# A change to a kernel

A Trainium2 kernel in raw Bass. Each change is traced through the code before it is run; then its result is given, and at the end why.

## The inputs

From the reference program:

~~~python
kernel_name = 'mk_gps_d1_gnn_r8_de25e9'
~~~

The reference program's inputs, by name, type and shape:

~~~text
x: float32 [2500, 256]
src: int32 [80000]
dst: int32 [80000]
L0_gnn_W_l: float32 [256, 256]
L0_gnn_W_r: float32 [256, 256]
L0_gnn_att: float32 [4, 64]
L0_gnn_bias: float32 [256]
L0_gnn_gamma: float32 [256]
L0_gnn_beta: float32 [256]
L0_mix_W_qk: float32 [2, 256, 256]
L0_mix_b_qk: float32 [2, 256]
L0_mix_W_v: float32 [256, 256]
L0_mix_b_v: float32 [256]
L0_mix_gamma: float32 [256]
L0_mix_beta: float32 [256]
L0_ffn_gate_w: float32 [256, 8]
L0_ffn_gate_b: float32 [8]
L0_ffn_w1: float32 [8, 256, 1024]
L0_ffn_b1: float32 [8, 1024]
L0_ffn_w2: float32 [8, 1024, 256]
L0_ffn_b2: float32 [8, 256]
~~~

## The kernel

This version passes the check below. Parts that the changes do not touch are left out, as marked.

~~~python
from contextlib import ExitStack
import concourse.bass as bass
from concourse import mybir
F32 = mybir.dt.float32
BF16 = mybir.dt.bfloat16
I32 = mybir.dt.int32
I16 = mybir.dt.int16
U32 = mybir.dt.uint32
ALU = mybir.AluOpType
ACT = mybir.ActivationFunctionType
AX = mybir.AxisListType
P = 128
NODES, DIM = 2500, 256
HEADS, HEAD = 4, 64
EDGES = 80000
TILES = -(-NODES // P)
# ... lines 17 to 20 left out
PASSES = -(-NODES // SPAN)
SUBS = GROUPS + PASSES
G = 4
QUADS = SUBS // G
RUN = 8
SUBS_RUN = RUN * G
RUNS = QUADS // RUN
RING = 2 * RUN
TURNS = QUADS // RING
CHUNKS = -(-SUBS // P)
SUBS_PAD = CHUNKS * P
QUAD_EDGES = G * P
ROW = DIM + HEADS
ROW3 = 3 * DIM
# ... lines 35 to 39 left out
assert GROUPS * P == EDGES and QUADS * G == SUBS and RUNS * RUN == QUADS and TURNS * RING == QUADS
BIG = 1e30
EXPERTS, FF = 8, 1024
CAP = -(-5 * NODES // (4 * EXPERTS))
FCH = FF // P
CT = -(-CAP // 4)
CTS = [CT, CT, CT, CAP - 3 * CT]
# ... lines 47 to 53 stand in the diff
def settle(eng, m):
    eng.sem_inc(m.met, 1)
class Chain:
    def __init__(self, eng, sem, base):
        self.eng, self.sem, self.base, self.n = eng, sem, base, 0
    def step(self, ins, settled=None):
# ... lines 60 to 62 left out
        if settled:
            settle(self.eng, settled)
# ... lines 65 to 68 left out
def sem_set(nc, ctx, prefix, names):
    sems = {}
    for name in names.split():
        if name[-1] == "*":
            sems[name[:-1]] = [semaphore(nc, ctx, f"{prefix}_{name[:-1]}{i}") for i in range(2)]
        else:
            sems[name] = semaphore(nc, ctx, f"{prefix}_{name}")
    return sems
def semaphore(nc, ctx, name):
    if isinstance(ctx, list):
        ctx.append(nc.alloc_semaphore(name=name))
        return ctx[-1]
    return ctx.enter_context(nc.semaphore(name))
# ... lines 82 to 85 left out
def memory(nc, ctx):
    m = Memory()
    def sb(name, shape, dt=F32):
        return ctx.enter_context(nc.sbuf_tensor(name, shape, dt))
    def dram(name, shape, dt=F32):
        return nc.dram_tensor(name, shape, dt, kind="Internal").ap()
# ... lines 92 to 107 left out
    m.links = sb("links", [1, 4, SUBS_PAD], BF16)
    m.keep = sb("keep_cols", [P, QUADS])
    m.final = sb("final_rows", [P, TILES], I32)
    m.bank = [ctx.enter_context(nc.psum_tensor(f"bank{i}", [P, 512], F32)) for i in range(8)]
# ... lines 112 to 116 left out
    m.constants = ctx.enter_context(nc.semaphore("constants"))
    m.prepared = ctx.enter_context(nc.semaphore("prepared"))
    m.weights_in = [ctx.enter_context(nc.semaphore(f"weights_in{q}")) for q in range(2)]
    m.met = ctx.enter_context(nc.semaphore("met"))
    m.loaded = [ctx.enter_context(nc.semaphore(f"att_loaded{r}")) for r in range(4)]
    m.gathered = [ctx.enter_context(nc.semaphore(f"att_gathered{r}")) for r in range(RING)]
    m.shifted = ctx.enter_context(nc.semaphore("lam_shifted"))
    m.d_xl = dram("d_xl", (PAD, ROW))
    m.d_xr = dram("d_xr", (PAD, ROW3), BF16)
# ... lines 126 to 132 stand in the diff
        return ctx.enter_context(nc.sbuf_tensor(name, shape, dt))
# ... lines 134 to 141 stand in the diff
    m.key_max = sb("lambda_key_max", [P, DIM])[:, :]
    m.drow = sb("e_drow", [P, 4, QUAD_EDGES], BF16)
    m.xr = sb("e_xr", [P, 4, ROW3], BF16)
    m.used = [0, 0]
def ring_view(m, half, partitions, *shape, dt=F32):
# ... lines 147 to 149 left out
    at = m.used[half]
    m.used[half] += n
    assert m.used[half] <= EARLY * G * ROW
    flat = m.ring[:, half * EARLY * G:(half + 1) * EARLY * G, :].rearrange("p n c -> p (n c)")
    view = flat[0:partitions, at:at + n]
# ... lines 155 to 162 stand in the diff
    m.w1 = sb("w1_rows", [P, 2, 2, FF])
    m.w2 = sb("w2_rows", [P, 2, FCH, DIM])
    m.b1 = sb("b1_cols", [P, 2, FCH])
    m.b2 = sb("b2_cols", [P, 2, 2])
def rstd_pool(pool, out, var, halves):
    return pool.tensor_tensor(out, var, halves, ALU.pow)
def survey(nc, ctx, m, a):
    sb = lambda name, shape, dt=F32: ctx.enter_context(nc.sbuf_tensor(name, shape, dt))
    s = sem_set(nc, m.front, "sur", "ends att blank ones ident tri ids iotas later zeros half var rstd xn aug chain "
# ... lines 172 to 180 stand in the diff
    eids = sb("p_eids", [P, EXPERTS], I32)
    att_raw = sb("p_att_raw", [P, DIM])
    att_lin = sb("p_att_lin", [P, DIM])
    wa = sb("p_wa", [P, 2, DIM])
    w_l = sb("p_w_l", [P, 2, ROW])
# ... lines 186 to 201 left out
    passed = sb("n_passed", [PASSES, 2, SUBS_PAD], BF16)
# ... lines 203 to 230 left out
    links = sb("n_links", [P, 4, CHUNKS])
    links_t = sb("n_links_t", [4 * CHUNKS, P], BF16)
# ... lines 233 to 237 left out
    own = sb("n_own", [P, TILES])
    st = sb("a_st", [P, 2, 4, 6])
    mv = sb("a_mv", [P, TILES, 2])
    ve = sb("a_ve", [P, TILES])
    rs = sb("a_rs", [P, TILES])
# ... lines 243 to 249 stand in the diff
    ps_rk = [m.bank[0], m.bank[1], m.bank[2], m.bank[3]]
    ps_ends = [m.bank[4], m.bank[5]]
    ps_turn = [m.bank[4], m.bank[5]]
    ps_walk = m.bank[6][:, 256:256 + 3 * CHUNKS].rearrange("p (c k) -> p c k", k=3)
    ps_shift = m.bank[6][:, 320:320 + 2 * CHUNKS].rearrange("p (k c) -> p k c", k=2)
# ... lines 255 to 262 left out
    def by_sub(column):
        return column.unsqueeze(2).to_broadcast([P, CHUNKS, P])
    with nc.Block() as block:
        @block.sync
        def _(sp):
# ... lines 268 to 282 left out
            sp.wait_ge(s["blank"], 1)
# ... lines 284 to 286 left out
            for h in range(2):
                for i, vec in ((3, a.b_qk[1, :]), (0, a.mix_gamma), (1, a.mix_beta), (2, a.b_qk[0, :])):
                    sp.dma_start(m.cols[:, h, i:i + 1], vec[h * P:h * P + P].unsqueeze(1)).then_inc(m.constants, 16)
            sp.dma_start(m.bk_row[:, :], a.b_qk[1, :].unsqueeze(0)).then_inc(m.constants, 16)
            sp.dma_start(m.bv[:, :], a.b_v.partition_broadcast(P)).then_inc(m.constants, 16)
            for t, vec in ((m.bias, a.bias), (m.gamma, a.gamma), (m.beta, a.beta)):
                sp.dma_start(t[:, :], vec.partition_broadcast(P)).then_inc(m.constants, 16)
            for h in range(2):
                sp.dma_start(m.gate_w[:, h, :], a.gate_w[h * P:h * P + P, :]).then_inc(m.constants, 16)
# ... lines 296 to 315 stand in the diff
                if n == 14:
                    sp.wait_ge(s["tables"], 2)
                    sp.dma_start(m.d_rows.rearrange("(c p) e -> p c e", p=P), rows[:, :, :]).then_inc(s["stored"], 16)
            sp.wait_ge(s["tables"], 3)
            sp.dma_start(m.links[0:1, :, :].rearrange("o k (c p) -> o (k c) p", p=P), links_t[:, :]).then_inc(s["stored"], 16)
            sp.wait_ge(s["base"], 1)
            for r in range(4):
                sp.wait_ge(stored_r[r], 16)
            sp.wait_ge(s["stored"], 32)
            settle(sp, m)
            for k in range(4):
# ... lines 327 to 337 stand in the diff
                cols = slice(4 * b, 4 * b + 4)
                pool.wait_ge(s["var"], b + 1)
                rstd_pool(pool, rs[:, cols], ve[:, cols], neghalf[:, :]).then_inc(s["rstd"], 1)
            def edges_of(table, out, chunks, landed):
                for c in chunks:
                    pool.indirect_dma_start(out[:, c, :], None, table.rearrange("(g e) -> g e", e=P),
                                            bass.IndirectOffsetOnAxis(ap=row_of[:, c:c + 1], axis=0)).then_inc(landed, 16)
            def first_rows():
                pool.wait_ge(s["taken"], 2)
                for r in range(4):
                    pool.wait_ge(stored_l[r], 16 * FOURS)
                settle(pool, m)
                for i in range(EARLY * G):
                    pool.indirect_dma_start(m.ring[:, i, :], None, m.d_xl, bass.IndirectOffsetOnAxis(
                        ap=m.idx[:, i:i + 1], axis=0)).then_inc(m.gathered[i // G], 16)
            pool.memset(m.ones[:, :], 1.0).then_inc(s["ones"], 1)
            pool.memset(m.ident[:, :], 0.0).then_inc(s["ones"], 1)
            pool.memset(m.x[:, TILES - 1, :], 0.0).then_inc(s["blank"], 1)
# ... lines 356 to 369 left out
            pool.memset(m.keep[:, :], 1.0).then_inc(s["zeros"], 1)
# ... lines 371 to 375 left out
            pool.memset(held[:, :, :], 0.0).then_inc(s["zeros"], 1)
            pool.memset(join[:, :], 0.0).then_inc(s["zeros"], 1)
            roots(1)
            pool.wait_ge(s["places"], 1)
            edges_of(a.src, src_i, range(0, 3), s["fetched"])
            roots(2)
            edges_of(a.src, src_i, range(3, CHUNKS), s["fetched"])
            edges_of(a.dst, dst_i, range(0, 2), s["gathered"])
            roots(3)
            edges_of(a.dst, dst_i, range(2, CHUNKS), s["gathered"])
            roots(4)
# ... lines 387 to 393 stand in the diff
            ch = Chain(dve, s["chain"], 0)
            def variances(b):
                tiles = range(4 * b, 4 * b + 4)
                dve.wait_ge(fill[b], 16 if b < FOURS - 1 else 32)
                for n in tiles:
                    dve.bn_stats(st[:, b % 2, n % 4, :], m.x[:, n, :]).then_inc(s["norm"], 1)
                for n in tiles:
                    dve.wait_ge(s["norm"], 8 * b + n % 4 + 1)
                    dve.bn_aggr(mv[:, n, :], st[:, b % 2, n % 4, :]).then_inc(s["norm"], 1)
                dve.wait_ge(s["norm"], 8 * b + 8)
                dve.tensor_scalar(ve[:, 4 * b:4 * b + 4], mv[:, 4 * b:4 * b + 4, 1], LN_EPS, None, ALU.add).then_inc(s["var"], 1)
            def normals(b):
                dve.wait_ge(s["rstd"], b + 1)
                for n in range(4 * b, 4 * b + 4):
                    dve.tensor_scalar(m.xn[:, n, 0:DIM], m.x[:, n, :], mv[:, n, 0:1], rs[:, n:n + 1],
                                      ALU.subtract, ALU.mult).then_inc(s["xn"], 1)
            def remainder(n):
# ... lines 411 to 420 stand in the diff
                dve.wait_ge(s["keys"], n + 1)
                if n == 0:
                    dve.tensor_copy(m.key_max[:, :], m.keys[:, 0, :]).then_inc(s["peak"], 1)
                else:
                    dve.wait_ge(s["peak"], n)
                    dve.tensor_tensor(m.key_max[0:valid, :], m.key_max[0:valid, :], m.keys[0:valid, n, :], ALU.max).then_inc(s["peak"], 1)
            def passes():
                dve.wait_ge(s["iotas"], 3)
                dve.tensor_copy(number[:, :], number_i[:, :]).then_inc(s["chain"], 1)
                dve.tensor_scalar(limit[:, :], number_i[:, :], float(SPAN), None, ALU.mult).then_inc(s["chain"], 1)
                dve.tensor_scalar(hit[:, :, :], turn_i[:, :, :], 0.0, None, ALU.is_equal).then_inc(s["chain"], 1)
                dve.tensor_copy(m.lane[:, :], ids[:, 0:1, 0]).then_inc(s["chain"], 1)
                dve.wait_ge(s["ends"], 16)
                dve.tensor_copy(ends[:, :], ends_i[:, :]).then_inc(s["chain"], 1)
                dve.wait_ge(s["chain"], 4)
                dve.tensor_reduce(turn[:, :], hit[:, :, :], AX.X, ALU.add).then_inc(s["chain"], 1)
                dve.tensor_scalar(quadrant[:, :], m.lane[:, :], float(SPAN), None, ALU.is_ge).then_inc(s["chain"], 1)
                dve.wait_ge(s["chain"], 7)
                dve.tensor_copy(lanes[:, :, :], turn[:, :].unsqueeze(2).to_broadcast([PASSES, G, SPAN])).then_inc(s["chain"], 1)
                dve.tensor_copy(pair[:, 1:2], turn[:, 0:1]).then_inc(s["pair"], 1)
                ch.n = 8
            def score_weights():
                dve.wait_ge(s["att"], 16)
                dve.tensor_scalar(att_lin[:, :], att_raw[:, :], 0.2, None, ALU.mult).then_inc(s["scaled"], 1)
                dve.wait_ge(weights[0], 32)
                dve.wait_ge(s["scaled"], 1)
                for h in range(2):
                    dve.tensor_tensor(wa[:, h, :], w_l[:, h, 0:DIM], att_lin[:, :], ALU.mult).then_inc(s["wa"], 1)
                for h in range(2):
                    dve.wait_ge(s["wa"], h + 1)
                    dve.tensor_reduce(w_l[:, h, DIM:ROW], wa[:, h, :].rearrange("p (h c) -> p h c", h=HEADS), AX.X, ALU.add).then_inc(s["aug"], 1)
            def first_subs():
                dve.wait_ge(s["endsps"], 1)
# ... lines 454 to 463 left out
                dve.tensor_scalar(passed[:, 0, :], sub_i[:, :], first_at[:, 0:1], None, ALU.is_ge).then_inc(s["passed"], 1)
                dve.tensor_scalar(passed[:, 1, :], quad_i[:, :], first_at[:, 0:1], None, ALU.is_ge).then_inc(s["passed"], 1)
            def places():
                dve.wait_ge(s["walkps"], 1)
# ... lines 468 to 470 left out
                dve.tensor_scalar(row_of[:, :], place[:, :], float(GROUPS - 1), None, ALU.min).then_inc(s["places"], 1)
            def held_lanes():
                dve.wait_ge(s["walkps"], 2)
                dve.tensor_scalar(m.base[:, :], ps_base, float(LAST_BASE), None, ALU.min).then_inc(s["base"], 1)
                ch.step(dve.tensor_copy(held_at[:, :], ps_held))
                dve.wait_ge(s["zeros"], 1)
                dve.tensor_tensor(m.keep[:, 1:QUADS], held_at[:, 1:QUADS], held_at[:, 0:QUADS - 1], ALU.is_equal)
                ch.step(dve.tensor_scalar(upto[:, :], tile_i[:, :], quadrant[:, 0:1], None, ALU.add))
            def count_quads(b):
                for n in range(4 * b, 4 * b + 4):
                    if n >= 4:
                        dve.wait_ge(s["wa"], 2 + n - 3)
                    dve.tensor_scalar(junk2[:, n % 4, :], held_at[:, :], upto[:, n:n + 1], 0.0, ALU.is_le, ALU.add,
                                      accum_out=times[:, n:n + 1]).then_inc(s["wa"], 1)
            def final_rows():
                dve.tensor_scalar(own[:, :], m.lane[:, 0:1].to_broadcast([P, TILES]), float(-P), None, ALU.add).then_inc(s["wa"], 1)
                dve.wait_ge(s["wa"], 2 + TILES + 1)
                dve.scalar_tensor_tensor(out=m.final[:, :], in0=times[:, :], scalar=float(P), in1=own[:, :],
                                         op0=ALU.mult, op1=ALU.add)
                dve.tensor_scalar(start[:, 0, :], walk[:, 0, :], float(SPAN), None, ALU.mult).then_inc(s["chain"], 1)
                dve.tensor_scalar(start[:, 1, :], walk[:, 2, :], float(LAST_BASE), float(SPAN), ALU.min, ALU.mult).then_inc(s["chain"], 1)
                dve.tensor_scalar(start[:, 2, :], walk[:, 1, :], float(-P), 1.0, ALU.mult, ALU.add).then_inc(s["chain"], 1)
                ch.n += 3
            def fixed_rows():
# ... lines 495 to 498 left out
                dve.tensor_copy(m.tile_ids[:, :, :], ids[:, :, :]).then_inc(s["fixed"], 1)
                dve.tensor_scalar(up[:, :], diag_i[:, :], 1.0, None, ALU.is_equal).then_inc(s["shifts"], 1)
                dve.tensor_scalar(up_first[:, :], diag_i[:, :], float(1 - P), None, ALU.is_equal).then_inc(s["shifts"], 1)
                dve.tensor_scalar(down[:, :], diag_i[:, :], -1.0, None, ALU.is_equal).then_inc(s["shifts"], 1)
                dve.tensor_scalar(down_last[:, :], diag_i[:, :], float(P - 1), None, ALU.is_equal).then_inc(s["shifts"], 1)
                dve.tensor_scalar(inner[:, :], end_i[:, :], 0.0, None, ALU.not_equal).then_inc(s["fixed"], 1)
                dve.wait_ge(s["fixed"], 2)
                dve.tensor_reduce(inner1[:, :], inner[:, :], AX.X, ALU.min).then_inc(s["fixed"], 1)
                dve.tensor_scalar(m.xn[:, :, DIM], m.tile_ids[:, :, 0], float(NODES), None, ALU.is_lt)
            def edge_rows():
                dve.wait_ge(s["gathered"], 16 * CHUNKS)
                dve.wait_ge(s["zeros"], 3)
                dve.wait_ge(s["chain"], ch.n)
                ch.step(dve.tensor_copy(dst[:, :, :], dst_i[:, :, :]))
                dve.tensor_copy(held[:, 0, 1:CHUNKS + 1], dst[:, :, P - 1]).then_inc(s["links"], 1)
                dve.tensor_copy(held[:, 1, 1:CHUNKS + 1], walk[:, 0, :]).then_inc(s["links"], 1)
            def source_rows():
                dve.wait_ge(s["fetched"], 16 * CHUNKS)
                dve.tensor_copy(src[:, :, :], src_i[:, :, :]).then_inc(s["turned"], 1)
            def span_offsets():
                dve.tensor_tensor(rel[:, :, :], dst[:, :, :], by_sub(start[:, 0, :]), ALU.subtract).then_inc(s["chain"], 1)
                dve.tensor_tensor(cyc[:, :, :], dst[:, :, :], by_sub(start[:, 2, :]), ALU.add).then_inc(s["chain"], 1)
# ... lines 521 to 527 left out
            def cyclic_lanes():
                dve.wait_ge(s["chain"], ch.n)
                dve.tensor_tensor(cyc[:, :, :], cyc[:, :, :], inside[:, :, :], ALU.mult).then_inc(s["turned"], 1)
                dve.tensor_tensor(rel[:, :, :], dst[:, :, :], by_sub(start[:, 1, :]), ALU.subtract).then_inc(s["chain"], 1)
                ch.n += 1
            def window_offsets():
                dve.wait_ge(s["chain"], ch.n)
                dve.tensor_scalar(rel16[:, :, :], rel[:, :, :], -1.0, float(P), ALU.max, ALU.min).then_inc(s["tables"], 1)
                dve.wait_ge(s["zeros"], 4)
                dve.tensor_tensor(rows[:, :, 1:P], dst[:, :, 1:P], dst[:, :, 0:P - 1], ALU.not_equal).then_inc(s["chain"], 1)
                ch.n += 1
            def joins():
                dve.wait_ge(s["shiftps"], 1)
                dve.tensor_tensor(single[:, :], dst[:, :, 0], dst[:, :, P - 1], ALU.is_equal).then_inc(s["chain"], 1)
                dve.tensor_tensor(same[:, 0, :], ps_shift[:, 0, :], dst[:, :, 0], ALU.is_equal).then_inc(s["chain"], 1)
                dve.tensor_tensor(same[:, 1, :], ps_shift[:, 1, :], walk[:, 0, :], ALU.is_equal).then_inc(s["chain"], 1)
                ch.n += 3
                dve.wait_ge(s["chain"], ch.n)
                dve.tensor_tensor(join[:, 0:CHUNKS], same[:, 0, :], same[:, 1, :], ALU.mult).then_inc(s["links"], 1)
                dve.tensor_scalar(rows[:, :, 1:P], rows[:, :, 1:P], -BIG, None, ALU.mult).then_inc(s["chain"], 1)
                ch.n += 1
            def step_ends(chunks):
# ... lines 550 to 552 left out
                if chunks[-1] == CHUNKS - 1:
                    last.then_inc(s["tables"], 1)
            def sources():
                dve.wait_ge(s["turnps"], 1)
                dve.tensor_copy(m.idx[:, 0:half], ps_turn[0][:, :]).then_inc(s["taken"], 1)
                dve.tensor_copy(m.idx[:, half:SUBS_PAD], ps_turn[1][:, 0:SUBS_PAD - half]).then_inc(s["taken"], 1)
# ... lines 559 to 562 left out
                dve.tensor_tensor(links[:, 0, :], single[:, :], join[:, 0:CHUNKS], ALU.mult).then_inc(s["chain"], 1)
                dve.tensor_copy(links[:, 1, :], join[:, 0:CHUNKS]).then_inc(s["chain"], 1)
                ch.n += 2
                ch.step(dve.tensor_scalar(goes_on[:, :], ps_next, inner1[:, 0:1], None, ALU.mult))
                dve.tensor_tensor(links[:, 2, :], single[:, :], goes_on[:, :], ALU.mult).then_inc(s["chain"], 1)
                dve.tensor_copy(links[:, 3, :], goes_on[:, :]).then_inc(s["chain"], 1)
                ch.n += 2
                dve.wait_ge(s["chain"], ch.n)
                dve.tensor_scalar(links[:, :, :], links[:, :, :], -1.0, BIG, ALU.add, ALU.mult).then_inc(s["links"], 1)
# ... lines 572 to 576 left out
                dve.tensor_copy(links_t[:, :], ps_links).then_inc(s["tables"], 1)
# ... lines 578 to 639 left out
        def _(pe):
            def end_rows():
# ... lines 642 to 644 left out
                pe.matmul(ps_ends[1][0:PASSES, 0:GROUPS - half], m.ones[0:1, 0:PASSES], ends[:, half:GROUPS], start=True, stop=True).then_inc(s["endsps"], 1)
            def walks():
                pe.wait_ge(s["passed"], 2)
# ... lines 648 to 652 left out
                last.then_inc(s["walkps"], 1)
                pe.wait_ge(s["chain"], 8)
                pe.matmul(ps_base, pair[:, 0:1], passed[:, 0, 0:SUBS:G], start=True, stop=True)
                pe.matmul(ps_held, lanes[:, :, :].rearrange("p q l -> p (q l)"), passed[:, 0, G - 1:SUBS:G], start=True, stop=True).then_inc(s["walkps"], 1)
            def shifts():
                pe.wait_ge(s["links"], 2)
                pe.wait_ge(s["shifts"], 4)
# ... lines 660 to 662 left out
                last.then_inc(s["shiftps"], 1)
            def turn_sources():
                pe.wait_ge(s["turned"], 1)
                for c in range(CHUNKS):
                    last = pe.transpose(ps_turn[c // 4][:, c % 4 * P:c % 4 * P + P], src[:, c, :], m.ident[:, :])
                last.then_inc(s["turnps"], 1)
            def turn_lanes():
                pe.wait_ge(s["turned"], 2)
                pe.wait_ge(s["taken"], 2)
                for c in range(CHUNKS):
                    last = pe.transpose(ps_turn[c // 4][:, c % 4 * P:c % 4 * P + P], cyc[:, c, :], m.ident[:, :])
                last.then_inc(s["turnps"], 1)
            def next_joins():
                pe.wait_ge(s["links"], 3)
                pe.matmul(ps_next, down[:, :], join[:, 0:CHUNKS], start=True, stop=False)
                pe.matmul(ps_next, down_last[:, :], join[:, 1:CHUNKS + 1], start=False, stop=True).then_inc(s["shiftps"], 1)
            def turn_links():
                pe.wait_ge(s["links"], 4)
                pe.transpose(ps_links, links[:, :, :].rearrange("p k c -> p (k c)"), m.ident[:, :]).then_inc(s["linksps"], 1)
# ... lines 682 to 695 left out
            def right_product(n):
# ... lines 697 to 699 left out
                if n >= 4:
                    pe.wait_ge(s["rest"], n - 3)
# ... lines 702 to 732 left out
            for n in range(TILES):
                right_product(n)
                if n == 6:
                    shifts()
# ... lines 737 to 743 left out
        @block.scalar
        def _(act):
            def rows_turned(n):
                act.wait_ge(s["xtps"], n + 1)
                act.copy(m.xnt[:, n, :], ps_x[n % 2][:, 0:DIM]).then_inc(s["xt"], 1)
# ... lines 749 to 760 stand in the diff
                    act.wait_ge(stored_l[n % 4], n // 4 * 16)
                act.copy(xl[:, n % 4, :], ps_l[n % 2][:, 0:ROW]).then_inc(s["xl"], 1)
                act.wait_ge(s["xl"], n + 1)
                settle(act, m)
                act.dma_start(m.d_xl[n * P:n * P + P, :], xl[:, n % 4, :]).then_inc(stored_l[n % 4], 16)
# ... lines 766 to 776 left out
WEIGH_LAG = RUN + 3
# ... lines 778 to 781 left out
class Quad:
    def __init__(self, turn, slot):
        self.turn, self.slot = turn + slot // RING, slot % RING
        self.k = self.turn * RING + self.slot
        self.at = self.slot % RUN
        self.run = self.turn * 2 + self.slot // RUN
    def ago(self, n):
        return Quad(self.turn, self.slot - n)
    def of(self, n):
        return self.turn * (RING // n) + self.slot // n
    def known(self):
        return isinstance(self.k, int)
    def since(self, first):
        return not self.known() or self.k >= first
    def exists(self):
        return not self.known() or 0 <= self.k < QUADS
def over_quads(eng, body, behind=0):
    for slot in range(RING):
        body(Quad(0, slot))
    with eng.Fori(1, TURNS - 1) as turn:
        for slot in range(RING):
            body(Quad(turn, slot))
    for slot in range(RING + behind):
        body(Quad(TURNS - 1, slot))
# ... lines 806 to 812 stand in the diff
    xl = m.ring
    drow, xr = m.drow, m.xr
    sel = sb("e_sel", [P, 2, QUAD_EDGES], BF16)
    edge = sb("e_edge", [P, 2, G, DIM])
# ... lines 817 to 838 left out
    lam = sb("l_lam", [P, 2, DIM])
# ... lines 840 to 846 left out
    ctxt, ctx_turned = m.ctxt, m.w_q
# ... lines 848 to 851 left out
    FOURS = TILES // 4
# ... lines 853 to 863 left out
    def spread_link(kind, o):
        row = m.links[0:1, kind, bass.ds(o.run * SUBS_RUN, SUBS_RUN)]
        return row.unsqueeze(1).to_broadcast([1, HEADS, SUBS_RUN])
    with nc.Block() as block:
        @block.sync
        def _(sp):
            def load(q):
                r = q.slot % 4
                if q.since(4):
                    sp.wait_ge(s["sel"], q.k - 3)
                    sp.wait_ge(s["edges"], q.k - 3)
                    settle(sp, m)
                base = sp.value_load(m.base[0:1, bass.ds(q.k, 1)], min_val=0, max_val=LAST_BASE)
                sp.dma_start(drow[:, r, :], m.d_rel[bass.ds(q.k * G, G), :].rearrange("g e -> (g e)").partition_broadcast(P)).then_inc(loaded[r], 16)
                sp.dma_start(xr[:, r, :], m.d_xr[bass.ds(base * SPAN, P), :]).then_inc(loaded[r], 16)
            def load_rows(q):
                p = q.slot // RUN
                if q.since(2 * RUN):
                    sp.wait_ge(s["tops"], q.run - 1)
                    settle(sp, m)
                subs = bass.ds(q.run * SUBS_RUN, SUBS_RUN)
                sp.dma_start(rows[:, p, :], m.d_rows[subs, :].unsqueeze(0).to_broadcast([HEADS, SUBS_RUN, ROWS])).then_inc(s["rows"][p], 16)
            def store(q):
                r = q.slot % 4
                sp.wait_ge(s["acc"], q.k + 1)
                settle(sp, m)
                sp.dma_start(m.d_hist[bass.ds(q.k * P, P), :], flat(acc[:, r, :, :])).then_inc(stored[r], 16)
            def reload(b):
                tiles = slice(4 * b, min(4 * b + 4, TILES - 1))
                if b == 0:
                    sp.wait_ge(sl["ctxps"], 1)
# ... lines 895 to 911 stand in the diff
        def _(pool):
            def quad(q):
                p = q.slot // RUN
                if q.at == 0 and not q.known():
                    pool.wait_ge(s["idx"], q.run - 1)
                if q.known() and q.k < EARLY:
# ... lines 918 to 920 left out
                settle(pool, m)
                for g in range(G):
                    at = q.at * G + g
                    column = m.idx[:, q.k * G + g:q.k * G + g + 1] if q.known() else idx[p][:, at:at + 1]
                    pool.indirect_dma_start(xl[:, q.slot * G + g, :], None, m.d_xl, bass.IndirectOffsetOnAxis(
                        ap=column, axis=0)).then_inc(gathered[q.slot], 16)
                if q.known() and q.k == RING - 1:
                    pool.wait_ge(sl["var"], 2)
                    rstd_pool(pool, rs[:, :], ve[:, :], neghalf[:, :]).then_inc(sl["rstd"], 1)
            over_quads(pool, quad)
            pool.wait_ge(sl["mix"], 2)
            pool.tensor_tensor(m.b_mix[:, :], m.b_mix[:, :], m.beta[:, :], ALU.add).then_inc(sl["rowed"], 1)
            pool.wait_ge(sl["rowed"], 1)
            pool.wait_ge(sl["x"], 16 * (FOURS + 1))
            for b in range(FOURS):
                four = m.x[:, 4 * b:4 * b + 4, :]
                pool.tensor_tensor(four, four, m.b_mix[:, :].unsqueeze(1).to_broadcast([P, 4, DIM]), ALU.add)
        @block.vector
        def _(dve):
            dve.tensor_copy(att_relu, m.att_relu[:, :]).then_inc(s["fixed"], 1)
            dve.tensor_copy(lane_up, m.lane_up[:, :]).then_inc(s["fixed"], 1)
# ... lines 942 to 945 left out
            dve.memset(neghalf[:, :], -0.5).then_inc(sl["var"], 1)
            dve.wait_ge(s["init"], 4)
            dve.wait_ge(s["fixed"], 2)
            lamed = Chain(dve, sl["chain"], 0)
            def keys_less(b):
# ... lines 951 to 953 left out
                less = dve.tensor_tensor(keys, keys, ps_shift.unsqueeze(1).to_broadcast([P, 4, DIM]), ALU.add)
                if b < FOURS - 1:
                    less.then_inc(sl["less"], 1)
                else:
                    lamed.step(less)
                    dve.tensor_scalar(m.keys[:, TILES - 1, :], m.keys[:, TILES - 1, :], 0.0, None, ALU.min).then_inc(sl["less"], 1)
            def lambda_rows():
# ... lines 961 to 966 stand in the diff
                    lamed.step(dve.bn_stats(st[:, half, :], lam[:, half, :]), settled=m)
                    lamed.step(dve.bn_aggr(mv[:, half, :], st[:, half, :]))
                dve.tensor_scalar(ve[:, :], mv[:, :, 1], LN_EPS, None, ALU.add).then_inc(sl["var"], 1)
            def lambda_normal():
                dve.wait_ge(sl["rstd"], 1)
                lamed.step(dve.tensor_tensor(sc[:, :], rs[:, :], m.cols[:, :, 0], ALU.mult))
                for half in range(2):
                    lamed.step(dve.tensor_scalar(lam[:, half, :], lam[:, half, :], mv[:, half, 0:1], sc[:, half:half + 1],
                                                 ALU.subtract, ALU.mult))
                    dve.tensor_scalar(lam[:, half, :], lam[:, half, :], m.cols[:, half, 1:2], None, ALU.add).then_inc(sl["bn"], 1)
            def select(q):
                r, b = q.slot % 4, q.slot % 2
                dve.wait_ge(loaded[r], (q.of(4) + 1) * 32)
# ... lines 980 to 982 left out
            def sum_edges(q):
                b = q.slot % 2
                dve.wait_ge(s["edges"], q.k + 1)
                dve.wait_ge(gathered[q.slot], (q.turn + 1) * 64)
# ... lines 987 to 990 left out
            def relus(q):
                b = q.slot % 2
                dve.scalar_tensor_tensor(out=edge[:, b, 0:2, :], in0=ps_edge[b][0][:, :].rearrange("p (g c) -> p g c", g=2), scalar=0.0,
                                         in1=m.att_relu[:, :].unsqueeze(1).to_broadcast([P, 2, DIM]),
                                         op0=ALU.max, op1=ALU.mult).then_inc(s["relu"], 1)
                dve.wait_ge(s["summed"], q.k + 1)
                dve.scalar_tensor_tensor(out=edge[:, b, 2:4, :], in0=edge[:, b, 2:4, :], scalar=0.0,
                                         in1=att_relu.unsqueeze(1).to_broadcast([P, 2, DIM]),
                                         op0=ALU.max, op1=ALU.mult).then_inc(s["relu"], 1)
            def scores(q):
                b, p = q.slot % 2, q.slot // RUN
                dve.wait_ge(s["relu"], 2 * q.k + 2)
                dve.tensor_reduce(score[:, p, :, q.at * G:q.at * G + G].rearrange("p h g -> p g h"),
                                  edge[:, b, :, :].rearrange("p g (h c) -> p g h c", h=HEADS), AX.X, ALU.add).then_inc(s["score"], 1)
            def spread(q):
# ... lines 1006 to 1008 left out
                dve.tensor_tensor(selt[:, b, :, :], lane_up.unsqueeze(1).to_broadcast([P, G, P]),
                                  m.cyclic[:, bass.ds(q.k * G, G)].unsqueeze(2).to_broadcast([P, G, P]),
                                  ALU.is_equal).then_inc(s["selt"], 1)
            def add_sums(q):
# ... lines 1013 to 1019 left out
                if q.since(4):
                    dve.wait_ge(stored[r], q.of(4) * 16)
                dve.scalar_tensor_tensor(out=flat(acc[:, r, :, :]), in0=flat(before), scalar=m.keep[:, bass.ds(q.k, 1)],
                                         in1=ps_agg[q.slot % 2], op0=ALU.mult, op1=ALU.add).then_inc(s["acc"], 1)
            def share_weights(q):
                b = q.slot % 2
                dve.wait_ge(s["ex"], q.k + 1)
                dve.tensor_tensor(prod[:, b, 2:4, :, 0:HEAD], xl[:, q.slot * G + 2:q.slot * G + 4, 0:DIM].rearrange("p g (h c) -> p g h c", h=HEADS),
                                  prod[:, b, 2:4, :, HEAD:HCOLS].to_broadcast([P, 2, HEADS, HEAD]), ALU.mult).then_inc(s["shares"], 1)
            def linear(o):
                p = o.slot // RUN
                dve.wait_ge(s["score"], o.k + RUN)
                dve.tensor_tensor(score[:, p, :, :], score[:, p, :, :],
                                  xl[:, p * SUBS_RUN:(p + 1) * SUBS_RUN, DIM:ROW].rearrange("p i h -> p h i"), ALU.add).then_inc(s["lin"], 1)
            def scan_on(o):
                p = o.slot // RUN
                dve.wait_ge(s["turned"], o.run + 1)
# ... lines 1037 to 1047 left out
            def chain_on(o):
                p = o.slot // RUN
                dve.wait_ge(s["heads"], 2 * o.run + 2)
                dve.wait_ge(s["links"], 2 * o.run + 2)
# ... lines 1052 to 1061 left out
            def first_gap(o):
                dve.wait_ge(s["carried"], 2 * o.run + 2)
                dve.tensor_tensor(drop[:, :], carried[:, 0, :, 0], bwd[:, 0:P:SUBS_RUN], ALU.subtract).then_inc(s["drop"], 1)
# ... lines 1065 to 1079 left out
            def less_tops(o):
                p = o.slot // RUN
                dve.wait_ge(s["topped"], o.run + 1)
                dve.tensor_tensor(flat(diff[:, p, :, :]), flat(score[:, p, :, :]), ps_turn, ALU.subtract).then_inc(s["diff"], 1)
# ... lines 1084 to 1092 left out
            def quad(q):
# ... lines 1094 to 1096 left out
                at = q.at if closing else None
# ... lines 1098 to 1148 left out
        def _(pe):
# ... lines 1150 to 1251 left out
            def quad(q):
                o = q.ago(RUN + q.at)
                at = q.at if o.exists() and q.since(RUN) else None
# ... lines 1255 to 1286 left out
        def _(act):
# ... lines 1288 to 1308 left out
            def links(o):
# ... lines 1310 to 1343 left out
def node_update(nc, ctx, m, a):
    sb = lambda name, shape, dt=F32: ctx.enter_context(nc.sbuf_tensor(name, shape, dt))
    s = sem_set(nc, m.sems, "upd", "init row den share out neg_part low_e mixps hid joined stats1 aggr1 var1 rstd1 turned x1 stats2 aggr2 var2 rstd2 shift norm normps normt logits gex gexed oh posps gate_chain packed placed kept scattered")
    fetched = [m.sems.enter_context(nc.semaphore(f"upd_fetched{b}")) for b in range(TILES // 4)]
    bias, gamma, gate_w, gate_b = m.bias, m.gamma, m.gate_w, m.gate_b
    FOURS = TILES // 4
# ... lines 1350 to 1372 left out
    which = sb("u_which", [P, TILES])
    hot = sb("u_hot", [P, TILES, EXPERTS])
    before = sb("u_before", [P, TILES + 1, EXPERTS])
# ... lines 1376 to 1378 left out
    at = sb("u_at", [P, TILES])
# ... lines 1380 to 1388 left out
    def mix(n):
        return ps_mix[n // 4 % 2][n % 4 // 2][:, n % 2 * DIM:n % 2 * DIM + DIM]
    with nc.Block() as block:
# ... lines 1392 to 1474 left out
        def _(dve):
# ... lines 1476 to 1505 left out
            def places(b):
# ... lines 1507 to 1569 left out
            def shifts(b):
# ... lines 1571 to 1641 left out
def experts(nc, ctx, m, a):
    sb = lambda name, shape, dt=F32: ctx.enter_context(nc.sbuf_tensor(name, shape, dt))
# ... lines 1644 to 1659 left out
    with nc.Block() as block:
        @block.sync
        def _(sp):
            def load_rows(e):
                if e >= 4:
                    sp.wait_ge(s["out"], (e - 3) * 2)
                for j in range(4):
                    lo = e * CAP + j * CT
# ... lines 1668 to 1678 left out
        def _(pool):
# ... lines 1680 to 1682 left out
            for e in range(EXPERTS):
                q = e % 2
                pool.wait_ge(s["index"], 2 * e + 2)
                for j, n in enumerate(CTS):
                    if j % 2 == 0:
                        pool.wait_ge(s["out"], 2 * e + j // 2 + 1)
                    pool.indirect_dma_start(a.out, bass.IndirectOffsetOnAxis(ap=index[0:n, q, j:j + 1], axis=0), out[0:n, q, j, :], None,
                                            bounds_check=NODES - 1, oob_is_err=False).then_inc(s["stored"][q], 16)
        @block.tensor
        def _(pe):
# ... lines 1693 to 1731 left out
            pe.wait_ge(s["blank"], 1)
# ... lines 1733 to 1742 left out
        def _(act):
            def keep_rows(e):
                for half in range(2):
                    act.wait_ge(s["rowst"], e * 2 + 1 + half)
                    act.copy(rowst[:, e % 2, half, :], m.bank[half][:, 0:CAP]).then_inc(s["rowsb"], 1)
# ... lines 1748 to 1762 left out
        def _(dve):
            def tokens(e):
                q = e % 2
                dve.wait_ge(landed[e % 4], (e // 4 + 1) * 64)
                if e >= 2:
                    dve.wait_ge(s["stored"][q], e // 2 * 64)
# ... lines 1769 to 1773 left out
            def results(e, i):
# ... lines 1775 to 1779 left out
                dve.tensor_tensor(one, m.bank[6 + i][0:CT, :].rearrange("p (j c) -> p j c", j=2),
                                  rows[e % 4][0:CT, two, DIM + 1:DIM + 2].to_broadcast([CT, 2, DIM]), ALU.mult).then_inc(s["shared"], 1)
# ... lines 1782 to 1786 left out
                settle(dve, m)
                for p in range(3):
                    dve.copy_predicated(one, flaw[:, p, :, :], subst[0:CT, p, :, :]).then_inc(s["mended"], 1)
                    dve.wait_ge(s["mended"], 3 * k + p + 1)
                    if p < 2:
                        settle(dve, m)
                if e >= 2:
                    dve.wait_ge(s["stored"][q], e // 2 * 64)
                dve.tensor_tensor(out[0:CT, q, two, :], one, rows[e % 4][0:CT, two, HEAD_COLS:PACK], ALU.add).then_inc(s["out"], 1)
            dve.wait_ge(s["blank"], 4)
# ... lines 1797 to 1806 left out
def graph_block(nc, x, src, dst, W_l, W_r, att, bias, gamma, beta, W_qk, b_qk, W_v, b_v, mix_gamma, mix_beta,
# ... lines 1808 to 1811 left out
    a.W_qk, a.b_qk, a.W_v, a.b_v, a.mix_gamma, a.mix_beta = W_qk, b_qk, W_v, b_v, mix_gamma, mix_beta
    a.gate_w, a.gate_b, a.w1, a.b1, a.w2, a.b2 = gate_w, gate_b, w1, b1, w2, b2
    with ExitStack() as whole:
        m = memory(nc, whole)
        m.sems = whole
# ... lines 1817 to 1823 stand in the diff
            nc.all_engine_barrier()
            with ExitStack() as buffers:
                attend(nc, buffers, m, a)
        with ExitStack() as back:
            back_memory(nc, back, m)
            for stage in (node_update, experts):
                with ExitStack() as buffers:
                    stage(nc, buffers, m, a)
def kernel(**inputs):
# ... lines 1833 to 1838 left out
    for name in _INS:
        a = _np.ascontiguousarray(inputs[name])
        arrays[f"in_{name}_dram"] = a
        args.append(nc.dram_tensor(f"in_{name}_dram", a.shape, _mybir.dt.from_np(a.dtype), kind="ExternalInput").ap())
    args.append(nc.dram_tensor("out_0_dram", (NODES, DIM), F32, kind="ExternalOutput").ap())
# ... lines 1844 to 1846 left out
~~~

## The check

Each version is built for the chip and then run in the instruction-level simulator with its race detector on. The run must end, and the outputs must be finite and agree with the reference within bounds. A version can fail by a data race, a semaphore race, a deadlock, NaN or inf, wrong values, a read of memory that it has not written, or a refusal by the build. The simulator fills memory that was never written with NaN and refuses most reads of bytes that still belong to an earlier tile.

## Change 1, to the kernel above

~~~diff
--- before.py
+++ after.py
@@ -47,7 +47,8 @@
 TRASH = EXPERTS * CAP
 HEAD_COLS = DIM + 4
 PACK = HEAD_COLS + DIM
-ZERO_ROWS = 4
+BLANKS = 2 * (TURNS - 2)
+BLANK = -(-(TRASH + 1) // (2 * BLANKS)) * 2
 EARLY = RING // 2
 LN_EPS = 1e-5
 CONSTANTS = 20 * 16
@@ -126,7 +127,7 @@
     m.d_rel = dram("d_rel", (SUBS_PAD, P), BF16)
     m.d_rows = dram("d_rows", (SUBS_PAD, ROWS))
     m.d_hist = dram("d_hist", (QUADS * P, ACC))
-    m.d_in = dram("d_in", (TRASH + ZERO_ROWS, PACK))
+    m.d_in = dram("d_in", (BLANK * BLANKS, PACK))
     return m
 def shared_memory(nc, ctx, m):
     def sb(name, shape, dt=F32):
@@ -134,8 +135,10 @@
     m.ring = sb("gathered_rows", [P, RING * G, ROW])
     m.cols = sb("lambda_cols", [P, 2, 4])
     m.keys = m.x
-    m.w_q = sb("lambda_w_q", [P, 2, DIM])[:, :, :]
-    m.w_v = sb("lambda_w_v", [P, 2, DIM])[:, :, :]
+    lambda_w = sb("lambda_w", [P, 4, DIM])
+    m.w_q = lambda_w[:, 0:2, :]
+    m.w_v = lambda_w[:, 2:4, :]
+    m.blank = lambda_w[:, :, :].rearrange("p k d -> p (k d)")[0:BLANK // 2, 0:PACK]
     m.ctxt = sb("lambda_ctxt", [P, 2, DIM + 1])[:, :, :]
     m.bv = sb("lambda_bv", [P, DIM])[:, :]
     m.bk_row = sb("lambda_bk_row", [1, DIM])[:, :]
@@ -155,8 +158,6 @@
     if dt == I32:
         view = view.bitcast(I32)
     return view if len(shape) == 1 else view.rearrange("p (a b) -> p a b", a=shape[0])
-def front_memory(nc, ctx, m):
-    m.zero = ctx.enter_context(nc.sbuf_tensor("zero", [P, ZERO_ROWS, PACK], F32))
 def back_memory(nc, ctx, m):
     def sb(name, shape, dt=F32):
         return ctx.enter_context(nc.sbuf_tensor(name, shape, dt))
@@ -172,9 +173,10 @@
                 "wa scaled norm fixed endsps passed walkps places shifts gathered fetched links shiftps turned turnps taken linksps tables stored "
                 "xtps xt right left hi keys rest mid xr xl peak base pair maxps peaks top topps bottom")
     FOURS = TILES // 4
+    RIGHTS = 8
     fill = [semaphore(nc, m.front, f"sur_fill{b}") for b in range(FOURS)]
     weights = [semaphore(nc, m.front, f"sur_weights{k}") for k in range(2)]
-    stored_r = [semaphore(nc, m.front, f"sur_stored_r{r}") for r in range(4)]
+    stored_r = [semaphore(nc, m.front, f"sur_stored_r{r}") for r in range(RIGHTS)]
     stored_l = [semaphore(nc, m.front, f"sur_stored_l{r}") for r in range(4)]
     lane = sb("p_lane", [P, P], I32)
     ids = sb("p_ids", [P, TILES, 2], I32)
@@ -243,7 +245,7 @@
     neghalf = sb("a_neghalf", [P, 4])
     rest = sb("a_rest", [P, 2, DIM])
     xl = sb("a_xl", [P, 4, ROW])
-    xr3 = sb("a_xr3", [P, 4, ROW3], BF16)
+    xr3 = sb("a_xr3", [P, RIGHTS, ROW3], BF16)
     mx = sb("l_mx", [P, 2])
     ps_x = [m.bank[0], m.bank[1]]
     ps_l = [m.bank[2], m.bank[3]]
@@ -296,20 +298,10 @@
                 sp.dma_start(m.w_q[:, h, :], a.W_qk[0, h * P:h * P + P, :]).then_inc(m.constants, 16)
                 sp.dma_start(m.w_v[:, h, :], a.W_v[h * P:h * P + P, :]).then_inc(m.constants, 16)
             sp.dma_start(m.gate_b[:, :], a.gate_b.partition_broadcast(P)).then_inc(m.constants, 16)
-            blank = TRASH + ZERO_ROWS
-            m.zero_stored = 16 * -(-blank // (P * ZERO_ROWS))
-            def blank_slots(lo):
-                n = min(P * ZERO_ROWS, blank - lo) // ZERO_ROWS
-                sp.dma_start(m.d_in[lo:lo + n * ZERO_ROWS, :].rearrange("(p r) c -> p r c", r=ZERO_ROWS),
-                             m.zero[0:n, :, :]).then_inc(m.prepared, 16)
             for n in range(TILES):
                 sp.wait_ge(s["xr"], n + 1)
                 settle(sp, m)
-                sp.dma_start(m.d_xr[n * P:n * P + P, :], xr3[:, n % 4, :]).then_inc(stored_r[n % 4], 16)
-                if n == 6:
-                    sp.wait_ge(s["zeros"], 5)
-                if n >= 6 and n % 2 == 0 and (n - 6) * 2 * P < blank:
-                    blank_slots((n - 6) * 2 * P)
+                sp.dma_start(m.d_xr[n * P:n * P + P, :], xr3[:, n % RIGHTS, :]).then_inc(stored_r[n % RIGHTS], 16)
                 if n == 8:
                     sp.wait_ge(s["tables"], 1)
                     sp.dma_start(m.d_rel.rearrange("(c p) e -> p c e", p=P), rel16[:, :, :]).then_inc(s["stored"], 16)
@@ -327,11 +319,11 @@
                 base = sp.value_load(m.base[0:1, k:k + 1], min_val=0, max_val=LAST_BASE)
                 sp.dma_start(m.drow[:, k, :], m.d_rel[k * G:k * G + G, :].rearrange("g e -> (g e)").partition_broadcast(P)).then_inc(m.loaded[k], 16)
                 sp.dma_start(m.xr[:, k, :], m.d_xr[bass.ds(base * SPAN, P), :]).then_inc(m.loaded[k], 16)
+            for r in range(RIGHTS):
+                sp.wait_ge(stored_r[r], 16 * len(range(r, TILES, RIGHTS)))
             for r in range(4):
-                sp.wait_ge(stored_r[r], 16 * FOURS)
                 sp.wait_ge(stored_l[r], 16 * FOURS)
             sp.wait_ge(s["stored"], 48)
-            sp.wait_ge(m.prepared, m.zero_stored)
         @block.gpsimd
         def _(pool):
             def roots(b):
@@ -387,7 +379,6 @@
             pool.memset(rows[:, :, 0:PEN], 0.0).then_inc(s["zeros"], 1)
             pool.affine_select(out=m.tri[:, :], in_=m.ones[:, :], compare_op=ALU.is_ge, fill=0.0, base=0,
                                pattern=[[1, P]], channel_multiplier=-1).then_inc(s["tri"], 1)
-            pool.memset(m.zero[:, :, :], 0.0).then_inc(s["zeros"], 1)
             first_rows()
         @block.vector
         def _(dve):
@@ -411,10 +402,10 @@
                 dve.wait_ge(s["hi"], n + 1)
                 if n >= 2:
                     dve.wait_ge(s["xr"], n - 1)
-                dve.tensor_tensor(rest[:, n % 2, :], ps_rk[n % 4][:, 0:DIM], xr3[:, n % 4, 0:DIM], ALU.subtract).then_inc(s["rest"], 1)
+                dve.tensor_tensor(rest[:, n % 2, :], ps_rk[n % 4][:, 0:DIM], xr3[:, n % RIGHTS, 0:DIM], ALU.subtract).then_inc(s["rest"], 1)
             def last_part(n):
                 dve.wait_ge(s["mid"], n + 1)
-                dve.tensor_tensor(xr3[:, n % 4, 2 * DIM:3 * DIM], rest[:, n % 2, :], xr3[:, n % 4, DIM:2 * DIM],
+                dve.tensor_tensor(xr3[:, n % RIGHTS, 2 * DIM:3 * DIM], rest[:, n % 2, :], xr3[:, n % RIGHTS, DIM:2 * DIM],
                                   ALU.subtract).then_inc(s["xr"], 1)
             def peak(n):
                 valid = LAST if n == TILES - 1 else P
@@ -749,12 +740,12 @@
             def right_part(n):
                 act.wait_ge(s["right"], n + 1)
                 act.copy(m.keys[:, n, :], ps_rk[n % 4][:, DIM:2 * DIM]).then_inc(s["keys"], 1)
-                if n >= 4:
-                    act.wait_ge(stored_r[n % 4], n // 4 * 16)
-                act.copy(xr3[:, n % 4, 0:DIM], ps_rk[n % 4][:, 0:DIM]).then_inc(s["hi"], 1)
+                if n >= RIGHTS:
+                    act.wait_ge(stored_r[n % RIGHTS], n // RIGHTS * 16)
+                act.copy(xr3[:, n % RIGHTS, 0:DIM], ps_rk[n % 4][:, 0:DIM]).then_inc(s["hi"], 1)
             def middle_part(n):
                 act.wait_ge(s["rest"], n + 1)
-                act.copy(xr3[:, n % 4, DIM:2 * DIM], rest[:, n % 2, :]).then_inc(s["mid"], 1)
+                act.copy(xr3[:, n % RIGHTS, DIM:2 * DIM], rest[:, n % 2, :]).then_inc(s["mid"], 1)
             def left_part(n):
                 act.wait_ge(s["left"], n + 1)
                 if n >= 4:
@@ -806,7 +797,7 @@
 def attend(nc, ctx, m, a):
     sb = lambda name, shape, dt=F32: ctx.enter_context(nc.sbuf_tensor(name, shape, dt))
     s = sem_set(nc, m.sems, "att", "init idx sel edges summed relu score lin turned run top ends heads fwd bwd carried drop cols raised tops topped diff rr f fac ex prod selt agg old acc rows* links fixed shares")
-    sl = sem_set(nc, m.sems, "lam", "chain less e ctxps ctx wqps wq turnedps turned lamps lam var rstd bn mixps mix rowed x")
+    sl = sem_set(nc, m.sems, "lam", "chain less e ctxps ctx wqps wq turnedps turned lamps lam var rstd bn mixps mix rowed x clear")
     loaded, gathered = m.loaded, m.gathered
     stored = [m.sems.enter_context(nc.semaphore(f"att_stored{r}")) for r in range(4)]
     idx = [sb(f"e_idx{q}", [P, SUBS_RUN], I32) for q in range(2)]
@@ -895,17 +886,25 @@
                 sp.dma_start(m.x[:, tiles, :], a.x[tiles.start * P:tiles.stop * P, :].rearrange("(t p) c -> p t c", p=P)).then_inc(sl["x"], 16)
                 if b == FOURS - 1:
                     sp.dma_start(m.x[0:LAST, TILES - 1, :], a.x[(TILES - 1) * P:NODES, :]).then_inc(sl["x"], 16)
+            def blank_slots(q):
+                sp.wait_ge(sl["clear"], 1)
+                settle(sp, m)
+                sp.dma_start(m.d_in[bass.ds((q.of(RUN) - 2) * BLANK, BLANK), :].rearrange("(p r) c -> p r c", r=2),
+                             m.blank.unsqueeze(1).to_broadcast([BLANK // 2, 2, PACK])).then_inc(m.prepared, 16)
             def quad(q):
                 if q.exists():
                     if q.since(4):
                         load(q)
                     if q.at == 0:
                         load_rows(q)
+                if not q.known() and q.at == 4:
+                    blank_slots(q)
                 if q.known() and QUADS <= q.k < QUADS + FOURS:
                     reload(q.k - QUADS)
                 if q.since(STORE_LAG):
                     store(q.ago(STORE_LAG))
             over_quads(sp, quad, behind=STORE_LAG)
+            sp.wait_ge(m.prepared, 16 * BLANKS)
             for r in range(4):
                 sp.wait_ge(stored[r], 16 * (QUADS // 4))
         @block.gpsimd
@@ -961,6 +960,7 @@
                 dve.wait_ge(sl["ctx"], 2)
                 lamed.step(dve.reciprocal(rz[:, :], ctxt[:, :, DIM]))
                 dve.wait_ge(sl["lamps"], 1)
+                dve.memset(m.blank, 0.0).then_inc(sl["clear"], 1)
                 for half in range(2):
                     lamed.step(dve.scalar_tensor_tensor(out=lam[:, half, :], in0=ps_lam[:, half * DIM:half * DIM + DIM],
                                                         scalar=rz[:, half:half + 1], in1=m.bv, op0=ALU.mult, op1=ALU.add))
@@ -1817,7 +1817,6 @@
         with ExitStack() as front:
             shared_memory(nc, front, m)
             with ExitStack() as buffers:
-                front_memory(nc, buffers, m)
                 m.front = []
                 survey(nc, buffers, m, a)
             nc.clear_and_free_semaphores(m.front)
~~~

### Trace

1. Hunks in order.
 - Constants: `ZERO_ROWS` goes; `BLANKS` and `BLANK` appear.
 - `m.d_in`'s row count is now written `BLANK * BLANKS`.
 - `m.w_q` and `m.w_v` become slices of one `lambda_w` [P,4,DIM]; `m.blank` is a view over it.
 - `front_memory` (`m.zero`) and its call go.
 - Survey: `RIGHTS = 8`; `stored_r` has 8 semaphores; `xr3` has 8 slots.
 - sp: the blank stores go, the d_xr store uses `n % RIGHTS`, and the tail waits change.
 - pool: the memset of `m.zero` and its fifth `zeros` increment go.
 - dve and act: `xr3` indices move to `n % RIGHTS`.
 - attend: new semaphore `clear`, new `blank_slots` on sp in the loop, a final wait on `m.prepared`, and a dve memset of `m.blank`.

2. Sizes. GROUPS is 80000/128 = 625. The asserts need SUBS divisible by 64; SPAN is in left-out lines, but 32 gives PASSES 79 and SUBS 704, so QUADS 176 and TURNS 11. CAP is 391, TRASH 3128, PACK 516. BLANKS = 2*9 = 18. BLANK = ceil(3129/36)*2 = 174. BLANK*BLANKS = 3132, which equals the former TRASH + 4. BLANK//2 = 87 partitions, within 128.

3. Is the view legal? `lambda_w[:, :, :].rearrange("p k d -> p (k d)")[0:BLANK // 2, 0:PACK]` takes 516 of 1024 columns on partitions 0 to 86. It covers all of w_q (512 columns) and four columns of w_v. It is a dense fp32 SBUF operand, and VectorE can memset it.

4. Does the union of the loop's stores cover d_in? `over_quads` runs turn 0 and turn 10 with known numbers and `Fori(1, TURNS - 1)` for turns 1 to 9. `if not q.known() and q.at == 4` fires at slots 4 and 12. `q.of(RUN) - 2` is turn*2 + slot//8 - 2: turn 1 gives 0 and 1, turn 5 gives 8 and 9, turn 9 gives 16 and 17. Rows run from 0 to 17*174+173 = 3131, each named once. `prepared` reaches 18*16 = 288, the value in `sp.wait_ge(m.prepared, 16 * BLANKS)`. The wait is for the full total, so partial completions of DMAs sharing that semaphore cannot satisfy it early.

5. Is the DMA's shape sound? The destination is [87,2,516] from `"(p r) c -> p r c"`; the source is [87,516] with an inserted step-0 dim of 2. Dim 0 alone steps partitions. The Trainium skill's DMA page lets a source repeat while a destination may not; here only the source does. The largest divisor of 87 up to 16 is 3, so few engines work, which costs speed only.

6. Does the memset destroy live data? `ctxt, ctx_turned = m.ctxt, m.w_q` shows that w_q is reused for the turned context. The memset stands after `dve.wait_ge(sl["lamps"], 1)`. That same wait lets the following operations read both halves of `ps_lam`, so the increment must follow the last lambda matmul. The tensor engine page says matmuls complete in program order, so reads of ctx_turned and w_v by that product are finished. The names `wqps wq turnedps turned lamps` place the w_q transpose and the ctx_turned write before it. PE's own lambda lines are left out. No printed line reads or writes w_q or w_v after lamps. dve's next operations use ps_lam, rz, m.bv and lam, all outside the blank.

7. Is the dve neighbour still ordered? The reciprocal's chain wait and the lamps wait precede the memset on the same queue, and the `scalar_tensor_tensor` comes behind both. VectorE is strict FIFO, so both waits still guard it. The memset has no dve consumer.

8. Is memset to DMA ordered? `.then_inc(sl["clear"], 1)` rides on the memset; sp runs `wait_ge(sl["clear"], 1)`, then `settle`, then the DMA. There is a single incrementer and no clear within the loop. Later trips find the value still 1. The buffer is not rewritten, and its frame closes only after sp has waited for 288.

9. Can sp deadlock on `clear`? sp first waits at turn 1, slot 4, k = 20. It has by then issued `load(20)`, which already needed sel and edges at 17, and load_rows for runs 0 to 2. Pool at `q.k == RING - 1` waits `sl["var"] >= 2`, produced at the end of `lambda_rows`, before it issues any gather of turn 1. dve cannot sum edges of quad 16 without those gathers, so `lambda_rows` must lie before that on dve. sp at k = 20 is past every input that point needs. `reload` belongs to the last turn. No cycle closes.

10. sp's 288 wait stands before the end of attend's block. d_in's scatter and read belong to later stages. The removed survey wait on `m.zero_stored` covered only the removed stores.

11. `zeros` counts: keep, held, join and rows give 1 to 4. Printed waits are 1, 3 and 4; the wait for 5 left together with the memset that fed it.

12. Ring of xr3. `right_part` writes slot n%8 `hi`, `remainder` reads it, `middle_part` writes DIM to 2*DIM, `last_part` reads that and writes the last third, and sp stores it: all use RIGHTS. First trips 0 to 7 need no wait. n = 8 waits stored_r[0] >= 16, so tile 0's store has read the slot. n = 16 waits 32, and n = 19 waits stored_r[3] >= 32. One DMA at a time is in flight per semaphore, as act holds the next write. Bank use stays n%4 and is guarded by hi and rest as before.

13. Early read of d_xr by sp: `for r in range(4): sp.wait_ge(stored_r[r], 16)` covers tiles 0 to 3. Is that still enough? It proves the same tiles as before. By `xr >= 20`, act has also seen stores 0 to 11 finish (n = 8 to 19). Formerly it was 0 to 15. The first four quads carry at most 2048 edges out of 80000 in destination order, whose windows should sit near row 0, far under row 1536.

14. Tail counts: `len(range(r, 20, 8))` is 3 for r 0 to 3 and 2 for r 4 to 7, so 48 and 32, matching all stores. No increment is pending when `m.front` is cleared.

15. Space: survey loses 4*516*4 = 8256 bytes and gains 4*768*2 = 6144 bytes per partition, so it shrinks. attend is unchanged. Four more front semaphores and one lambda semaphore are needed.

16. Weighing. No fault was found on the printed lines. The riskiest new access is the memset over w_q and part of w_v, closed by `dve.wait_ge(sl["lamps"], 1)`. The next is its DMA read, closed by `clear`. What remains is an unseen later user of ctx_turned or w_v. The forecast is a pass.

Verdict before the run: it passes the check (chance of passing: 84 in 100).

### Result

The version failed with a semaphore race.

~~~text
SemaphoreRace: SP (I-159) waits for semaphore $160 sur_stored >= 32, which can be met by SP (I-135) (incremented it to 32) and also by SP (I-152) (incremented it to 48): on hardware the wait may pass after either.
~~~

## Trying a fix

The message sets `sp.wait_ge(s["stored"], 32)` (I-159) against two stores on SP. `d_rel` raises the count to 16, `d_rows` (I-135) to 32, and `links` (I-152), issued before the wait, to 48. Nothing now places the `links` increment after the `d_rows` one. Formerly `act` at n = 19 waited for `stored_r[3]` >= 64, the store of tile 15, issued on SP behind `d_rows`. Both use sixteen engines, and a semaphore write lands after earlier writes of its engine, so `xr` >= 20 implied `d_rows`. The line `act.wait_ge(stored_r[n % RIGHTS], n // RIGHTS * 16)` now reaches only tile 11. A repair must wait for 32 before issuing `links`. Moving the existing wait does that without another semaphore; the `stored_r` waits themselves remain chained by `act`.

~~~diff
--- before.py
+++ after.py
@@ -310,9 +310,9 @@
                     sp.dma_start(m.d_rows.rearrange("(c p) e -> p c e", p=P), rows[:, :, :]).then_inc(s["stored"], 16)
             sp.wait_ge(s["tables"], 3)
+            sp.wait_ge(s["stored"], 32)
             sp.dma_start(m.links[0:1, :, :].rearrange("o k (c p) -> o (k c) p", p=P), links_t[:, :]).then_inc(s["stored"], 16)
             sp.wait_ge(s["base"], 1)
             for r in range(4):
                 sp.wait_ge(stored_r[r], 16)
-            sp.wait_ge(s["stored"], 32)
             settle(sp, m)
             for k in range(4):
~~~

At the moved wait only `d_rel` and `d_rows` can have raised `stored`, and both are needed for 32; `links` is issued afterwards. Both stores are already issued, so no cycle arises. The early reads of `d_rel` still follow the wait and `settle`, and the tail count stays 48. The ring keeps its eight slots and no space changes. The remaining risk is a second fault hidden so far, mainly in the new blank stores of `attend` or on left-out lines. Chance of passing: 82 in 100.

The patched version passed the check.

The pass confirms that waiting for 32 before the `links` store closes the race, and the check found no second fault; the patched version was not run on a chip. It cures the fault and keeps the eight slots. It gives up letting `links` be in flight beside `d_rows`. "A repair must wait for 32 before issuing `links`" is too strong: a separate semaphore for `links` would also serve. No other printed place needs mending.

## Why change 1 failed

The rule is how a wait for at least a count is judged: an increment it did not count is safe if ordered after the wait, or after the increments it counted. Before the change the second ordering held, as a side effect of the four-slot reuse wait; that the checker credits queue order this way is inferred.

On a chip it is likely harmless (not run): the loads after the wait read `d_rel` and early `d_xr`. The DMA page makes each increment land after that engine's earlier writes, and both 128-partition stores use all 16 engines, so tile 11's store covers `d_rel`. The old end wait took the full 48.

The trace in hindsight. Step 13 held the deciding fact: "By `xr >= 20`, act has also seen stores 0 to 11 finish" and "Formerly it was 0 to 15". It applied this only to the rows of `d_xr`. It did not ask what else sp had issued between tiles 11 and 15, and so missed the `d_rows` store at `n == 14`.

No step visited `sp.wait_ge(s["stored"], 32)`, although three increments of 16 on that semaphore and the later `sp.wait_ge(s["stored"], 48)` are printed.

Step 14 counted `stored_r` and found nothing pending, but left out `stored`. Its counts, and those of step 12, hold: the slot reuse itself is sound. Step 16 is false where it leaves only "an unseen later user of ctx_turned or w_v" as a risk: the wait and the two stores that raced are all on printed lines. The forecast's chosen risk, the memset over `w_q`, stands unchanged in the patched version, which passed.

To carry over. When a ring of DMA buffers is deepened, list the other DMAs on the same queue whose completion the old reuse wait implied, and check each intermediate wait on a semaphore that several of them share.
